# A change to a kernel

A Trainium2 kernel in raw Bass. Each change is traced through the code before it is run; then its result is given, and at the end why.

## The kernel

This version passes the check below.

~~~python
from contextlib import ExitStack
import concourse.bass as bass
from concourse import mybir
ALU = mybir.AluOpType
ACT = mybir.ActivationFunctionType
F32 = mybir.dt.float32
BF16 = mybir.dt.bfloat16
AX_X = mybir.AxisListType.X
P = 128
QMAX = 127.0
SMALLEST_SCALE = 1e-8
MAGIC = 12582912.0
PAD = 4
def adaln_ffn(nc, x, x_blocks, cond_ctx, bias, taps_wide, w_gate_up, w_down, out):
    N, C, L = x.shape
    BLOCK = 4 * PAD
    CI = P // BLOCK
    K = PAD * 2 + 1
    GROUPS = C // CI
    INTER = w_gate_up.shape[0]
    assert N == P and CI == 8 and L == 512
    KT = L // P
    JT = -(-INTER // P)
    TAIL = INTER - (JT - 1) * P
    REACH = BLOCK + 2 * PAD
    BLOCKS = x_blocks.shape[2]
    SPAN = 512 // CI
    SPANS = L // SPAN
    PER_SPAN = SPAN // BLOCK
    LEAST = 16
    LEFT = LEAST - 2 * PAD
    WIDTH = LEFT + REACH
    SLOTS = GROUPS * SPANS
    assert BLOCKS == L // BLOCK + 1 and taps_wide.shape == (CI, C * WIDTH + BLOCK - 1)
    CT = 4
    CHUNK = CT * P
    CHUNKS = C * N // CHUNK
    TPG = CI * P
    with ExitStack() as ctx:
        def sb(name, shape, dt=F32):
            return ctx.enter_context(nc.sbuf_tensor(name, shape, dt))
        def sem(name):
            return ctx.enter_context(nc.semaphore(name))
        xq_t = sb("xq_t", [P, KT, C * N], BF16)
        x_scale_row = sb("x_scale_row", [P, C * N])
        wgu_t = sb("wgu_t", [P, 2, KT, INTER], BF16)
        wd_t = sb("wd_t", [P, JT, L], BF16)
        ACT_TILES = 7
        MAX_A, MAX_B, PLACES = 4, 8, JT + 2
        TOP, RATES = MAX_A, MAX_B
        h_mem = sb("h_mem", [P, 2 * PLACES * CHUNK])
        hq = sb("hq", [P, 2, JT, CHUNK], BF16)
        wd_scale_row = sb("wd_scale_row", [P, L])
        sg_mem = sb("sg_mem", [P, 3 * CHUNK])
        slab0 = sb("slab0", [P, BLOCKS * N])
        down_out = sb("down_out", [P, 2, L])
        xo_mem = sb("xo_mem", [P, CT * L])
        toeplitz = sb("toeplitz", [P, GROUPS, CI, WIDTH])
        ident = sb("ident", [P, P])
        ident_bf = sb("ident_bf", [P, P], BF16)
        cond_ctx_sb = sb("cond_ctx_sb", [P, N + C])
        bias_sb = sb("bias_sb", [P, C])
        shift = sb("shift", [P, C])
        gu_max = sb("gu_max", [P, JT, 2])
        gu_scale = sb("gu_scale", [P, JT, 2])
        gu_inv = sb("gu_inv", [P, JT, 2])
        d_max = sb("d_max", [P, KT])
        d_scale = sb("d_scale", [P, KT])
        d_inv = sb("d_inv", [P, KT])
        y_part = sb("y_part", [P, 2, CI, SPANS // 2])
        y_max = sb("y_max", [P, 2, CI])
        x_scale = sb("x_scale", [P, C])
        x_inv = sb("x_inv", [P, C])
        h_max = sb("h_max", [P, 2, CT])
        h_top = sb("h_top", [P, 2, CT])
        h_scale = sb("h_scale", [P, 2, CT])
        h_inv = sb("h_inv", [P, 2, CT])
        h_rate = sb("h_rate", [P, 2, CT])
        h = [h_mem[:, b * PLACES * CHUNK:(b + 1) * PLACES * CHUNK].rearrange("p (j t) -> p j t", t=CHUNK)
             for b in range(2)]
        slabs = [slab0[:, :].rearrange("p (b n) -> p b n", n=N),
                 h_mem[:, 0:BLOCKS * N].rearrange("p (b n) -> p b n", n=N)]
        y = [h_mem[:, BLOCKS * N + b * CI * L:BLOCKS * N + (b + 1) * CI * L].rearrange("p (c l) -> p c l", c=CI)
             for b in range(2)]
        sg = [sg_mem[:, b * CHUNK:(b + 1) * CHUNK] for b in range(3)]
        hq_words = hq[:, :, :, :].rearrange("p b j t -> p (b j t)").bitcast(F32)
        w_in = hq_words[:, 0:4 * 2 * L].rearrange("p (s m l) -> p s m l", s=4, m=2)
        wd_in = hq_words[:, 0:KT * INTER].rearrange("p (o j) -> p o j", o=KT)
        wq = sg_mem[:, 0:2 * L].bitcast(BF16).rearrange("p (s m l) -> p s m l", s=2, m=2)
        wdq = sg_mem[:, :].bitcast(BF16)[:, 0:INTER]
        yq = xo_mem[:, :].bitcast(BF16).rearrange("p (c l) -> p c l", c=CI)
        xo = xo_mem[:, :].rearrange("p (c l) -> p c l", c=CT)
        banks = [ctx.enter_context(nc.psum_tensor(f"bank{i}", [P, 512], F32)) for i in range(8)]
        conv_bank = banks[0:4]
        w_bank, xq_bank = banks[4:6], banks[6:8]
        gate_bank, up_bank, down_bank = banks[0:3], banks[3:6], banks[6:8]
        def max_bank_of(c):
            return down_bank[0] if isinstance(c, int) and c == 0 else gate_bank[2]
        def rate_bank_of(c):
            return down_bank[1] if isinstance(c, int) and c == 0 else up_bank[2]
        last_bank = [down_bank[0], down_bank[1], gate_bank[0], up_bank[0]]
        last_out = [down_out[:, 0, :], down_out[:, 1, :], sg[0], sg[1]]
        def halves(bank):
            return bank[:, :].bitcast(BF16)
        small_in = sem("small_in")
        taps_in = sem("taps_in")
        first_blocks_in = sem("first_blocks_in")
        slab_in = [[sem(f"slab_in{b}_half{n}") for n in range(2)] for b in range(2)]
        w_tile_in = [sem(f"w_tile_in{s}") for s in range(4)]
        wd_tile_in = [sem(f"wd_tile_in{o}") for o in range(KT)]
        ident_step = sem("ident_step")
        ctx_done = sem("ctx_done")
        shift_ready = sem("shift_ready")
        conv_done = sem("conv_done")
        y_ready = sem("y_ready")
        y_part_ready = sem("y_part_ready")
        y_max_ready = sem("y_max_ready")
        x_scale_ready = sem("x_scale_ready")
        x_inv_ready = sem("x_inv_ready")
        y_rounded = sem("y_rounded")
        yq_ready = sem("yq_ready")
        xq_turned = sem("xq_turned")
        xq_copied = sem("xq_copied")
        gu_max_ready = sem("gu_max_ready")
        gu_scale_ready = sem("gu_scale_ready")
        gu_inv_ready = sem("gu_inv_ready")
        gate_rounded = sem("gate_rounded")
        up_rounded = sem("up_rounded")
        wq_ready = sem("wq_ready")
        w_turned = sem("w_turned")
        w_copied = sem("w_copied")
        d_max_ready = sem("d_max_ready")
        d_scale_ready = sem("d_scale_ready")
        d_inv_ready = sem("d_inv_ready")
        d_rounded = sem("d_rounded")
        wdq_ready = sem("wdq_ready")
        tail_zero = sem("tail_zero")
        gate_done = sem("gate_done")
        up_done = sem("up_done")
        gate_scaled = sem("gate_scaled")
        silu_done = sem("silu_done")
        h_ready = sem("h_ready")
        max_part = sem("max_part")
        max_turned = sem("max_turned")
        h_max_ready = sem("h_max_ready")
        h_step = sem("h_step")
        rate_ready = sem("rate_ready")
        rate_turned = sem("rate_turned")
        rate_row_ready = sem("rate_row_ready")
        h_rated = sem("h_rated")
        h_rounded = sem("h_rounded")
        rounded_seen = sem("rounded_seen")
        hq_ready = sem("hq_ready")
        hq_last_ready = sem("hq_last_ready")
        h_rated_dve = sem("h_rated_dve")
        hq_ready_dve = sem("hq_ready_dve")
        out_ready_dve = sem("out_ready_dve")
        down_done = sem("down_done")
        down_scaled = sem("down_scaled")
        out_ready = sem("out_ready")
        residual_in = [sem(f"residual_in{t}") for t in range(CT)]
        stored = [sem(f"stored{t}") for t in range(CT)]
        GATE_UP_SLOTS = [0, 1, 2, 4, 5, 6, 8, 9, 10, 12, 13]
        DOWN_SLOTS = [17, 20, 23, 26]
        ROUND, CONVERT, TURN, COPY = 1, 2, 4, 5
        def weights_at(slots, q, lag):
            return slots.index(q - lag) if q - lag in slots else None
        ROUND_SLOTS = [[SPANS * (g + 1) + 3 * c // 4 for c in range(CI)] for g in range(GROUPS)]
        def channels_at(q, lag):
            return [(g, c) for g in range(GROUPS) for c in range(CI) if ROUND_SLOTS[g][c] + lag == q]
        XQ_USES = []
        for g in range(GROUPS):
            first = SPANS * (g + 1)
            if g == GROUPS - 1:
                XQ_USES += [(first + 4, "scales of w_down", g, 0)]
            XQ_USES += [(first + 2, "scales", g, 0), (first + 3, "scales", g, 1)]
            XQ_USES += [(first + at, "tokens", g, p) for p, at in enumerate((5, 6, 8, 9))]
        XQ_USES.sort(key=lambda use: use[0])
        XQ_PER_GROUP = 2 + CI // 2
        def xq_uses_at(q, lag):
            return [n for n, use in enumerate(XQ_USES) if use[0] + lag == q]
        W_USES = JT + 2 * KT
        LAST = CHUNKS - 1
        POOL_RATES = [j for j in range(JT) if j % 3 == 0 and j]
        DVE_RATES = [j for j in range(JT) if j not in POOL_RATES]
        ACT_CONVERTS, DVE_CONVERTS = list(range(0, JT, 2)), list(range(1, JT, 2))
        def rows(j):
            return P if j < JT - 1 else TAIL
        def place(j):
            return j + (j >= 4) + (j >= 7)
        block = ctx.enter_context(nc.Block())
        @block.sync
        def _(sp):
            def load_slab(g, n):
                if g >= 2 and not n:
                    sp.wait_ge(conv_done, SPANS * (g - 1))
                half = BLOCKS // 2 + 1
                blocks = slice(half, BLOCKS) if n else slice(0, half)
                sp.dma_start(slabs[g % 2][:, blocks, :], x_blocks[g, :, blocks, :]).then_inc(slab_in[g % 2][n], 16)
            def load_w(j):
                if j >= 4:
                    sp.wait_ge(wq_ready, j - 3)
                r = rows(j)
                sp.dma_start(w_in[0:r, j % 4, :, :], w_gate_up[P * j:P * j + r, :, :]).then_inc(w_tile_in[j % 4], 16)
            first = PER_SPAN * 2 + 1
            sp.dma_start(slabs[0][:, 0:first, :], x_blocks[0, :, 0:first, :]).then_inc(first_blocks_in, 16)
            load_w(0)
            sp.dma_start(slabs[0][:, first:BLOCKS // 2 + 1, :], x_blocks[0, :, first:BLOCKS // 2 + 1, :])\
                .then_inc(slab_in[0][0], 16)
            load_w(1)
            load_w(2)
            load_slab(0, 1)
            load_w(3)
            load_w(4)
            load_slab(1, 0)
            load_w(5)
            load_slab(1, 1)
            load_w(6)
            load_w(7)
            load_slab(2, 0)
            load_w(8)
            load_slab(2, 1)
            load_w(9)
            load_w(10)
            sp.wait_ge(wq_ready, JT)
            for o in range(KT):
                sp.dma_start(wd_in[:, o, :], w_down[P * o:P * (o + 1), :]).then_inc(wd_tile_in[o], 16)
            load_slab(3, 0)
            load_slab(3, 1)
            def load_residual(c, t):
                sp.dma_start(xo[:, t, :], x[:, bass.ds(CT * c + t, 1), :].rearrange("n c l -> n (c l)"))\
                    .then_inc(residual_in[t], 16)
            def store(c, t):
                sp.wait_ge(out_ready, CT * c + t + 1)
                sp.dma_start(out[:, bass.ds(CT * c + t, 1), :].rearrange("n c l -> n (c l)"), xo[:, t, :])\
                    .then_inc(stored[t], 16)
            def stored_then_load(c, t):
                sp.wait_ge(stored[t], 16 * (c + 1))
                load_residual(c + 1, t)
            sp.wait_ge(xq_turned, len(XQ_USES))
            for t in range(CT):
                load_residual(0, t)
            with sp.Fori(0, CHUNKS - 1) as c:
                for t in range(CT):
                    store(c, t)
                    if t:
                        stored_then_load(c, t - 1)
                stored_then_load(c, CT - 1)
            for t in range(CT):
                if t < 2:
                    store(LAST, t)
                else:
                    sp.wait_ge(out_ready_dve, t - 1)
                    sp.dma_start(out[:, CT * LAST + t, :], xo[:, t, :]).then_inc(stored[t], 16)
            for t in range(CT):
                sp.wait_ge(stored[t], 16 * CHUNKS)
        @block.gpsimd
        def _(pool):
            pool.memset(ident[:, :], 0.0).then_inc(ident_step, 1)
            pool.memset(ident_bf[:, :], 0.0).then_inc(ident_step, 1)
            pool.wait_ge(ident_step, 2)
            for m in (ident, ident_bf):
                pool.affine_select(out=m[:, :], in_=m[:, :], compare_op=ALU.not_equal, fill=1.0, base=0,
                                   pattern=[[-1, P]], channel_multiplier=1).then_inc(ident_step, 1)
            def round_gate(j):
                r = rows(j)
                pool.wait_ge(gu_inv_ready, j + 1)
                wj = w_in[0:r, j % 4, 0, :]
                pool.tensor_scalar(wj, wj, gu_inv[0:r, j, 0:1], MAGIC, ALU.mult, ALU.add).then_inc(gate_rounded, 1)
            def convert_gate_up(j):
                r = rows(j)
                pool.wait_ge(gate_rounded, j + 1)
                pool.wait_ge(up_rounded, j + 1)
                if j >= 2:
                    pool.wait_ge(w_turned, j - 1)
                pool.tensor_scalar(wq[0:r, j % 2, :, :], w_in[0:r, j % 4, :, :], -MAGIC, 1.0, ALU.add,
                                   ALU.mult).then_inc(wq_ready, 1)
            def convert_down(o):
                pool.wait_ge(d_rounded, o + 1)
                pool.wait_ge(w_turned, JT + 2 * o)
                pool.tensor_scalar(wdq, wd_in[:, o, :], -MAGIC, 1.0, ALU.add, ALU.mult).then_inc(wdq_ready, 1)
            def convert_y(g, c):
                n = CI * g + c
                pool.wait_ge(y_rounded, n + 1)
                if g:
                    pool.wait_ge(xq_turned, XQ_PER_GROUP * (g - 1) + 2 + c // 2 + 1)
                pool.tensor_scalar(yq[:, c, :], y[g % 2][:, c, :], -MAGIC, 1.0, ALU.add, ALU.mult)\
                    .then_inc(yq_ready, 1)
            for q in range(SLOTS + SPANS):
                for g, c in channels_at(q, 1):
                    convert_y(g, c)
                j = weights_at(GATE_UP_SLOTS, q, CONVERT)
                if j is not None:
                    convert_gate_up(j)
                j = weights_at(GATE_UP_SLOTS, q, ROUND)
                if j is not None:
                    round_gate(j)
                o = weights_at(DOWN_SLOTS, q, CONVERT)
                if o is not None:
                    convert_down(o)
            def add_residual(c, t):
                pool.wait_ge(residual_in[t], 16 * (c + 1))
                pool.wait_ge(down_scaled, CT * c + t + 1)
                pool.tensor_tensor(xo[:, t, :], xo[:, t, :], down_out[:, t % 2, :], ALU.add).then_inc(out_ready, 1)
            def quantise(c, u):
                pool.wait_ge(rate_row_ready, c + 1)
                for j in range(JT):
                    r = rows(j)
                    hj = h[u][0:r, place(j), :]
                    pool.tensor_tensor(hj, hj, h[u][0:r, RATES, :], ALU.mult).then_inc(h_rated, 1)
                    if j == 1 and not (isinstance(c, int) and c < 1):
                        add_residual(c - 1, CT - 1)
                if not (isinstance(c, int) and c < 2):
                    pool.wait_ge(down_done, CT * (c - 1))
                for j in range(ACT_TILES, JT):
                    r = rows(j)
                    pool.wait_ge(h_rounded, JT * c + j + 1)
                    pool.sem_inc(rounded_seen, 1)
                    pool.tensor_scalar(hq[0:r, u, j, :], h[u][0:r, place(j), :], -MAGIC, 1.0, ALU.add,
                                       ALU.mult).then_inc(hq_last_ready, 1)
            def stage(c, u):
                for t in range(CT - 1):
                    add_residual(c - 1, t)
                quantise(c, u)
            quantise(0, 0)
            stage(1, 1)
            with pool.Fori(0, (CHUNKS - 2) // 2 - 1) as k:
                stage(2 * k + 2, 0)
                stage(2 * k + 3, 1)
            stage(LAST - 1, 0)
            for t in range(CT - 1):
                add_residual(LAST - 1, t)
            pool.wait_ge(rate_row_ready, LAST + 1)
            for n, j in enumerate(POOL_RATES):
                hj = h[1][:, place(j), :]
                pool.tensor_tensor(hj, hj, h[1][:, RATES, :], ALU.mult).then_inc(h_rated, 1)
                if n == 0:
                    add_residual(LAST - 1, CT - 1)
            for t in range(2):
                add_residual(LAST, t)
        @block.scalar
        def _(act):
            act.dma_start(toeplitz[:, :, :, :].rearrange("p g c o -> p (g c o)"),
                          bass.AP(taps_wide.tensor, 0, [[taps_wide.shape[1], CI], [1, BLOCK], [1, C * WIDTH]]))\
                .then_inc(taps_in, 16)
            act.dma_start(cond_ctx_sb[:, :], cond_ctx).then_inc(small_in, 16)
            act.dma_start(bias_sb[:, :], bias.partition_broadcast(P)).then_inc(small_in, 16)
            def round_up(j):
                r = rows(j)
                act.wait_ge(gu_inv_ready, j + 1)
                wj = w_in[0:r, j % 4, 1, :]
                act.activation(wj, wj, ACT.Copy, bias=MAGIC, scale=gu_inv[0:r, j, 1:2]).then_inc(up_rounded, 1)
            def round_down(o):
                act.wait_ge(d_inv_ready, o + 1)
                act.activation(wd_in[:, o, :], wd_in[:, o, :], ACT.Copy, bias=MAGIC, scale=d_inv[:, o:o + 1])\
                    .then_inc(d_rounded, 1)
            def round_y(g, c):
                yc = y[g % 2][:, c, :]
                act.wait_ge(x_inv_ready, g + 1)
                act.activation(yc, yc, ACT.Copy, bias=MAGIC, scale=x_inv[:, CI * g + c:CI * g + c + 1])\
                    .then_inc(y_rounded, 1)
            def copy_gate_up(j):
                r = rows(j)
                act.wait_ge(w_turned, j + 1)
                src = halves(w_bank[j % 2]).rearrange("p (m k r) -> p m k r", m=2, k=KT)
                act.activation(wgu_t[:, :, :, P * j:P * j + r].rearrange("p m k r -> p (m k) r"),
                               src[:, :, :, 0:r].rearrange("p m k r -> p (m k) r"), ACT.Copy).then_inc(w_copied, 1)
            def copy_down(o):
                cols = slice(P * o, P * (o + 1))
                n = JT + 2 * o
                act.wait_ge(w_turned, n + 1)
                act.activation(wd_t[:, 0:8, cols],
                               halves(w_bank[n % 2]).rearrange("p (j r) -> p j r", j=8), ACT.Copy).then_inc(w_copied, 1)
                act.wait_ge(w_turned, n + 2)
                rest = halves(w_bank[(n + 1) % 2]).rearrange("p (j r) -> p j r", j=8)
                act.activation(wd_t[:, 8:JT - 1, cols], rest[:, 0:JT - 9, :], ACT.Copy)
                act.activation(wd_t[0:TAIL, JT - 1, cols], rest[0:TAIL, JT - 9, :], ACT.Copy).then_inc(w_copied, 1)
            def copy_xq(n):
                _, kind, g, p = XQ_USES[n]
                act.wait_ge(xq_turned, n + 1)
                bank = xq_bank[n % 2]
                if kind == "scales":
                    at = TPG * g + 512 * p
                    act.activation(x_scale_row[:, at:at + 512], bank[:, :], ACT.Copy).then_inc(xq_copied, 1)
                elif kind == "scales of w_down":
                    act.activation(wd_scale_row[:, :], bank[:, :], ACT.Copy).then_inc(xq_copied, 1)
                else:
                    at = TPG * g + 2 * P * p
                    act.activation(xq_t[:, :, at:at + 2 * P], halves(bank).rearrange("p (k t) -> p k t", k=KT),
                                   ACT.Copy).then_inc(xq_copied, 1)
            for q in range(SLOTS):
                for n in xq_uses_at(q, 1):
                    copy_xq(n)
                j = weights_at(GATE_UP_SLOTS, q, COPY)
                if j is not None:
                    copy_gate_up(j)
                o = weights_at(DOWN_SLOTS, q, COPY)
                if o is not None:
                    copy_down(o)
                for g, c in channels_at(q, 0):
                    round_y(g, c)
                j = weights_at(GATE_UP_SLOTS, q, ROUND)
                if j is not None:
                    round_up(j)
                o = weights_at(DOWN_SLOTS, q, ROUND)
                if o is not None:
                    round_down(o)
            def silu(c, u, j):
                r = rows(j)
                s = sg[j % 3][0:r, :]
                act.wait_ge(gate_scaled, JT * c + j + 1)
                act.activation(s, s, ACT.Silu, scale=gu_scale[0:r, j, 0:1]).then_inc(silu_done, 1)
            def round_h(c, u, j):
                r = rows(j)
                hj = h[u][0:r, place(j), :]
                act.wait_ge(h_rated, JT * c + j + 1)
                act.activation(hj, hj, ACT.Copy, bias=MAGIC).then_inc(h_rounded, 1)
            def convert_h(c, u, j):
                r = rows(j)
                if j == 0 and not (isinstance(c, int) and c < 2):
                    act.wait_ge(down_done, CT * (c - 1))
                act.wait_ge(h_rounded, JT * c + j + 1)
                act.activation(hq[0:r, u, j, :], h[u][0:r, place(j), :], ACT.Copy, bias=-MAGIC).then_inc(hq_ready, 1)
            def copy_rates(c, u):
                act.wait_ge(rate_turned, c + 1)
                act.activation(h[u][:, RATES, :], rate_bank_of(c)[:, :], ACT.Copy).then_inc(rate_row_ready, 1)
            def stage(c, u):
                last = 0
                for j in range(JT):
                    silu(c, u, j)
                    if isinstance(c, int) and c == 1:
                        if j == 4:
                            copy_rates(0, 0)
                        upto = (0, 0, 0, 0, 0, 1, 2, 3, 5, 6, JT)[j]
                    else:
                        upto = min(j + 1 + max(0, (j - 2) // 2), JT)
                    for i in range(last, upto):
                        round_h(c - 1, 1 - u, i)
                        if 0 < i <= ACT_TILES:
                            convert_h(c - 1, 1 - u, i - 1)
                    last = upto
                copy_rates(c, u)
            for j in range(JT):
                silu(0, 0, j)
                for n in xq_uses_at(SLOTS + j, 1):
                    copy_xq(n)
                for g, c in channels_at(SLOTS + j, 0):
                    round_y(g, c)
            stage(1, 1)
            with act.Fori(0, (CHUNKS - 2) // 2) as k:
                stage(2 * k + 2, 0)
                stage(2 * k + 3, 1)
            def convert_last(n, j):
                r = rows(j)
                if n == 0:
                    act.wait_ge(down_done, CT * (LAST - 1))
                act.wait_ge(h_rounded, JT * LAST + j + 1)
                act.activation(hq[0:r, 1, j, :], h[1][0:r, place(j), :], ACT.Copy, bias=-MAGIC).then_inc(hq_ready, 1)
            for j in range(JT):
                r = rows(j)
                if j in POOL_RATES:
                    act.wait_ge(h_rated, JT * LAST + POOL_RATES.index(j) + 1)
                else:
                    act.wait_ge(h_rated_dve, DVE_RATES.index(j) + 1)
                hj = h[1][0:r, place(j), :]
                act.activation(hj, hj, ACT.Copy, bias=MAGIC).then_inc(h_rounded, 1)
                if j in ACT_CONVERTS:
                    convert_last(ACT_CONVERTS.index(j), j)
        @block.vector
        def _(dve):
            def scale_of(top, scale, top_ready, scale_ready, n):
                dve.wait_ge(top_ready, n)
                dve.tensor_scalar(scale, top, 1.0 / QMAX, SMALLEST_SCALE, ALU.mult, ALU.max).then_inc(scale_ready, 1)
            def inverse_of(scale, inv, scale_ready, inv_ready, n):
                dve.wait_ge(scale_ready, n)
                dve.reciprocal(inv, scale).then_inc(inv_ready, 1)
            def weights(q, step):
                if q in GATE_UP_SLOTS:
                    j = GATE_UP_SLOTS.index(q)
                    r = rows(j)
                    if step == 0:
                        dve.wait_ge(w_tile_in[j % 4], 16 * (j // 4 + 1))
                        dve.tensor_reduce(gu_max[0:r, j, :], w_in[0:r, j % 4, :, :], AX_X, ALU.max,
                                          apply_absolute_value=True).then_inc(gu_max_ready, 1)
                    elif step == 1:
                        scale_of(gu_max[0:r, j, :], gu_scale[0:r, j, :], gu_max_ready, gu_scale_ready, j + 1)
                    else:
                        inverse_of(gu_scale[0:r, j, :], gu_inv[0:r, j, :], gu_scale_ready, gu_inv_ready, j + 1)
                elif q in DOWN_SLOTS:
                    o = DOWN_SLOTS.index(q)
                    if step == 0:
                        dve.wait_ge(wd_tile_in[o], 16)
                        dve.tensor_reduce(d_max[:, o:o + 1], wd_in[:, o, :], AX_X, ALU.max,
                                          apply_absolute_value=True).then_inc(d_max_ready, 1)
                    elif step == 1:
                        scale_of(d_max[:, o:o + 1], d_scale[:, o:o + 1], d_max_ready, d_scale_ready, o + 1)
                    else:
                        inverse_of(d_scale[:, o:o + 1], d_inv[:, o:o + 1], d_scale_ready, d_inv_ready, o + 1)
            def add_shift(q):
                g, i = divmod(q, SPANS)
                if i == 0 and g >= 2:
                    dve.wait_ge(yq_ready, CI * (g - 1))
                dve.wait_ge(conv_done, q + 1)
                dve.tensor_tensor(y[g % 2][:, :, SPAN * i:SPAN * (i + 1)],
                                  conv_bank[q % 4][:, :].rearrange("p (c l) -> p c l", c=CI),
                                  shift[:, CI * g:CI * (g + 1)].unsqueeze(2).broadcast_to([P, CI, SPAN]),
                                  ALU.add).then_inc(y_ready, 1)
            def fold_y(q):
                g, i = divmod(q, SPANS)
                dve.wait_ge(y_ready, q + 1)
                dve.tensor_reduce(y_part[:, g % 2, :, i // 2:i // 2 + 1], y[g % 2][:, :, SPAN * (i - 1):SPAN * (i + 1)],
                                  AX_X, ALU.max, apply_absolute_value=True).then_inc(y_part_ready, 1)
                if i == SPANS - 1:
                    cols = slice(CI * g, CI * (g + 1))
                    dve.wait_ge(y_part_ready, SPANS // 2 * (g + 1))
                    dve.tensor_reduce(y_max[:, g % 2, :], y_part[:, g % 2, :, :], AX_X, ALU.max).then_inc(y_max_ready, 1)
                    scale_of(y_max[:, g % 2, :], x_scale[:, cols], y_max_ready, x_scale_ready, g + 1)
                    inverse_of(x_scale[:, cols], x_inv[:, cols], x_scale_ready, x_inv_ready, g + 1)
            for q in range(SLOTS):
                if q == 0:
                    weights(q, 0)
                    dve.wait_ge(small_in, 32)
                    dve.wait_ge(ctx_done, 1)
                    dve.tensor_tensor(shift[:, :], xq_bank[0][:, 0:C], bias_sb[:, :], ALU.add).then_inc(shift_ready, 1)
                    weights(q, 1)
                    dve.wait_ge(shift_ready, 1)
                    weights(q, 2)
                    add_shift(q)
                    continue
                add_shift(q)
                weights(q, 0)
                if q % 2:
                    fold_y(q)
                weights(q, 1)
                weights(q, 2)
            def scale_gate(c, u, j):
                r = rows(j)
                if not (isinstance(c, int) and c == 0 and j < 3):
                    dve.wait_ge(h_ready, JT * c + j - (2 if j > 2 else 1))
                dve.wait_ge(gate_done, JT * c + j + 1)
                dve.tensor_tensor(sg[j % 3][0:r, :], gate_bank[j % 3][0:r, :],
                                  x_scale_row[0:r, bass.ds(c * CHUNK, CHUNK)], ALU.mult).then_inc(gate_scaled, 1)
            def multiply_up(c, u, j):
                r = rows(j)
                dve.wait_ge(up_done, JT * c + j + 1)
                dve.wait_ge(silu_done, JT * c + j + 1)
                dve.scalar_tensor_tensor(h[u][0:r, place(j), :], up_bank[j % 3][0:r, :], gu_scale[0:r, j, 1:2],
                                         sg[j % 3][0:r, :], ALU.mult, ALU.mult).then_inc(h_ready, 1)
            def fold_max(c, u, n, j, first, last, to):
                dve.wait_ge(h_ready, JT * c + j + 1)
                if n:
                    dve.wait_ge(max_part, 3 * c + n)
                dve.tensor_reduce(h[u][:, to, :], h[u][:, first:last + 1, :].rearrange("p j t -> p t j"), AX_X,
                                  ALU.max, apply_absolute_value=True).then_inc(max_part, 1)
            def gate_up_stage(c, u):
                scale_gate(c, u, 0)
                for j in range(1, JT):
                    scale_gate(c, u, j)
                    if j == 1 and not (isinstance(c, int) and c < 2):
                        dve.wait_ge(hq_ready, ACT_TILES * (c - 1))
                        dve.wait_ge(hq_last_ready, (JT - ACT_TILES) * (c - 1))
                    multiply_up(c, u, j - 1)
                    if j == 3 and isinstance(c, int) and c == 1:
                        token_rates(0, 0)
                    if j == 5:
                        fold_max(c, u, 0, 3, 0, MAX_A - 1, MAX_A)
                    if j == 8:
                        fold_max(c, u, 1, 6, MAX_A, MAX_B - 1, MAX_B)
            def last_fold(c, u):
                fold_max(c, u, 2, JT - 1, MAX_B, PLACES - 1, TOP)
            def token_rates(c, u):
                token_scale = x_scale[:, bass.ds(CT * c, CT)]
                dve.wait_ge(max_turned, c + 1)
                dve.tensor_reduce(h_max[:, u, :], max_bank_of(c)[:, :].rearrange("p (t s) -> p t s", t=CT), AX_X,
                                  ALU.max).then_inc(h_max_ready, 1)
                dve.wait_ge(h_max_ready, c + 1)
                dve.tensor_tensor(h_top[:, u, :], h_max[:, u, :], token_scale, ALU.mult).then_inc(h_step, 1)
                dve.wait_ge(h_step, 3 * c + 1)
                dve.tensor_scalar(h_scale[:, u, :], h_top[:, u, :], 1.0 / QMAX, SMALLEST_SCALE, ALU.mult,
                                  ALU.max).then_inc(h_step, 1)
                dve.wait_ge(h_step, 3 * c + 2)
                dve.reciprocal(h_inv[:, u, :], h_scale[:, u, :]).then_inc(h_step, 1)
                dve.wait_ge(h_step, 3 * c + 3)
                dve.tensor_tensor(h_rate[:, u, :], h_inv[:, u, :], token_scale, ALU.mult).then_inc(rate_ready, 1)
            def scale_down(c, u, t):
                if not (isinstance(c, int) and c == 0 and t < 2):
                    dve.wait_ge(out_ready, CT * c + t - 1)
                dve.wait_ge(down_done, CT * c + t + 1)
                dve.scalar_tensor_tensor(down_out[:, t % 2, :], down_bank[t % 2][:, :], h_scale[:, u, t:t + 1],
                                         wd_scale_row[:, :], ALU.mult, ALU.mult).then_inc(down_scaled, 1)
            def stage(c, u):
                gate_up_stage(c, u)
                scale_down(c - 1, 1 - u, 0)
                multiply_up(c, u, JT - 1)
                last_fold(c, u)
                scale_down(c - 1, 1 - u, 1)
                token_rates(c, u)
                for t in range(2, CT):
                    scale_down(c - 1, 1 - u, t)
            dve.wait_ge(yq_ready, CI * (GROUPS - 1))
            dve.wait_ge(w_turned, W_USES)
            for b in range(2):
                dve.memset(h[b][TAIL:P, PLACES - 1, :], 0.0).then_inc(tail_zero, 1)
            dve.wait_ge(tail_zero, 2)
            gate_up_stage(0, 0)
            multiply_up(0, 0, JT - 1)
            last_fold(0, 0)
            dve.wait_ge(yq_ready, CI * GROUPS)
            stage(1, 1)
            with dve.Fori(0, (CHUNKS - 2) // 2) as k:
                stage(2 * k + 2, 0)
                stage(2 * k + 3, 1)
            dve.wait_ge(rate_row_ready, CHUNKS)
            dve.wait_ge(down_done, CT * (LAST - 1))
            def convert_last(n, j):
                r = rows(j)
                dve.wait_ge(h_rounded, JT * LAST + j + 1)
                dve.tensor_scalar(hq[0:r, 1, j, :], h[1][0:r, place(j), :], -MAGIC, 1.0, ALU.add,
                                  ALU.mult).then_inc(hq_ready_dve, 1)
            converted = 0
            for n, j in enumerate(DVE_RATES):
                r = rows(j)
                hj = h[1][0:r, place(j), :]
                dve.tensor_tensor(hj, hj, h[1][0:r, RATES, :], ALU.mult).then_inc(h_rated_dve, 1)
                if converted < len(DVE_CONVERTS) and DVE_CONVERTS[converted] <= j - 3:
                    convert_last(converted, DVE_CONVERTS[converted])
                    converted += 1
            for n in range(converted, len(DVE_CONVERTS)):
                convert_last(n, DVE_CONVERTS[n])
            for t in range(CT):
                if t < 2:
                    dve.wait_ge(out_ready, CT * LAST + t - 1)
                dve.wait_ge(down_done, CT * LAST + t + 1)
                dve.scalar_tensor_tensor(last_out[t], last_bank[t][:, :], h_scale[:, 1, t:t + 1],
                                         wd_scale_row[:, :], ALU.mult, ALU.mult).then_inc(down_scaled, 1)
            for t in range(2, CT):
                dve.wait_ge(down_scaled, CT * LAST + t + 1)
                dve.wait_ge(residual_in[t], 16 * CHUNKS)
                dve.tensor_tensor(xo[:, t, :], xo[:, t, :], last_out[t], ALU.add).then_inc(out_ready_dve, 1)
        @block.tensor
        def _(pe):
            def conv_span(q):
                g, i = divmod(q, SPANS)
                if q == 0:
                    pe.wait_ge(first_blocks_in, 16)
                if q == 2 or (i == 0 and g):
                    pe.wait_ge(slab_in[g % 2][0], 16 * (g // 2 + 1))
                if i == SPANS // 2:
                    pe.wait_ge(slab_in[g % 2][1], 16 * (g // 2 + 1))
                if q >= 4:
                    pe.wait_ge(y_ready, q - 3)
                out_span = conv_bank[q % 4][:, :].rearrange("p (c l) -> p c l", c=CI)
                for b in range(PER_SPAN + 1):
                    first = BLOCK * b - 2 * PAD
                    lo, hi = max(first, 0), min(first + REACH, SPAN)
                    lo = min(lo, SPAN - LEAST)
                    tap = LEFT + lo - first
                    last = pe.matmul(out_span[:, :, lo:hi], slabs[g % 2][:, PER_SPAN * i + b, :],
                                     toeplitz[:, g, :, tap:tap + hi - lo],
                                     start=(b == 0), stop=(b == PER_SPAN), skip_group_check=True)
                last.then_inc(conv_done, 1)
            def turn_gate_up(j):
                r = rows(j)
                pe.wait_ge(wq_ready, j + 1)
                if j >= 2:
                    pe.wait_ge(w_copied, j - 1)
                dst = halves(w_bank[j % 2]).rearrange("p (m k r) -> p m k r", m=2, k=KT)
                for m in range(2):
                    for k in range(KT):
                        last = pe.transpose(dst[:, m, k, 0:r], wq[0:r, j % 2, m, P * k:P * (k + 1)],
                                            ident_bf[0:r, 0:r])
                last.then_inc(w_turned, 1)
            def turn_down(o):
                pe.wait_ge(wdq_ready, o + 1)
                for half, js in enumerate((range(0, 8), range(8, JT))):
                    n = JT + 2 * o + half
                    pe.wait_ge(w_copied, n - 1)
                    dst = halves(w_bank[n % 2]).rearrange("p (j r) -> p j r", j=8)
                    for j in js:
                        r = rows(j)
                        last = pe.transpose(dst[0:r, j - js[0], :], wdq[:, P * j:P * j + r], ident_bf[:, :])
                    last.then_inc(w_turned, 1)
            def spread(bank, column, n):
                for t in range(n):
                    last = pe.transpose(bank[:, P * t:P * (t + 1)], column(t).broadcast_to([P, P]), ident[:, :])
                return last
            def turn_xq(n):
                _, kind, g, p = XQ_USES[n]
                if n >= 2:
                    pe.wait_ge(xq_copied, n - 1)
                bank = xq_bank[n % 2]
                if kind == "scales":
                    pe.wait_ge(x_scale_ready, g + 1)
                    first = CI * g + 4 * p
                    spread(bank, lambda t: x_scale[:, first + t:first + t + 1], 4).then_inc(xq_turned, 1)
                elif kind == "scales of w_down":
                    pe.wait_ge(d_scale_ready, KT)
                    spread(bank, lambda t: d_scale[:, t:t + 1], KT).then_inc(xq_turned, 1)
                else:
                    pe.wait_ge(yq_ready, CI * g + 2 * p + 2)
                    dst = halves(bank).rearrange("p (k c n) -> p k c n", k=KT, c=2)
                    for k in range(KT):
                        for c in range(2):
                            last = pe.transpose(dst[:, k, c, :], yq[:, 2 * p + c, P * k:P * (k + 1)], ident_bf[:, :])
                    last.then_inc(xq_turned, 1)
            pe.wait_ge(taps_in, 16)
            for q in range(SLOTS):
                conv_span(q)
                if q == 1:
                    pe.wait_ge(small_in, 32)
                    pe.matmul(xq_bank[0][:, 0:C], cond_ctx_sb[:, 0:N], cond_ctx_sb[:, N:N + C], start=True, stop=True)\
                        .then_inc(ctx_done, 1)
                    pe.wait_ge(ident_step, 4)
                if q == SPANS:
                    pe.wait_ge(shift_ready, 1)
                j = weights_at(GATE_UP_SLOTS, q, TURN)
                if j is not None:
                    turn_gate_up(j)
                o = weights_at(DOWN_SLOTS, q, TURN)
                if o is not None:
                    turn_down(o)
                for n in xq_uses_at(q, 0):
                    turn_xq(n)
            def gate_up(c, u):
                last_use = [-((JT - 1 - j) % 3) for j in range(3)]
                for j in range(JT):
                    r = rows(j)
                    for m, (bank, done, free) in enumerate(((gate_bank, gate_done, gate_scaled),
                                                            (up_bank, up_done, h_ready))):
                        if not (isinstance(c, int) and c == 0 and j < 3):
                            pe.wait_ge(free, JT * c + (j - 2 if j > 2 else last_use[j]))
                        if j == 2 and not (isinstance(c, int) and c < 2):
                            pe.wait_ge(rate_row_ready if m else h_max_ready, c)
                        if isinstance(c, int) and c == 0 and m and j < 2:
                            if j == 0:
                                pe.wait_ge(y_ready, SLOTS)
                            else:
                                pe.wait_ge(w_copied, W_USES)
                        for k in range(KT):
                            last = pe.matmul(bank[j % 3][0:r, :], wgu_t[:, m, k, P * j:P * j + r],
                                             xq_t[:, k, bass.ds(c * CHUNK, CHUNK)], start=(k == 0), stop=(k == KT - 1))
                        last.then_inc(done, 1)
                    if isinstance(c, int) and c == 0:
                        for n in xq_uses_at(SLOTS + j, 0):
                            turn_xq(n)
                    if isinstance(c, int) and c == 1:
                        if j == 2:
                            pe.wait_ge(xq_copied, len(XQ_USES))
                            turn_max(0, 0)
                        if j == 4:
                            spread_rates(0, 0)
            def turn_max(c, u):
                pe.wait_ge(max_part, 3 * (c + 1))
                for t in range(CT):
                    last = pe.transpose(max_bank_of(c)[:, P * t:P * (t + 1)], h[u][:, TOP, P * t:P * (t + 1)], ident[:, :])
                last.then_inc(max_turned, 1)
            def spread_rates(c, u):
                pe.wait_ge(rate_ready, c + 1)
                spread(rate_bank_of(c), lambda t: h_rate[:, u, t:t + 1], CT).then_inc(rate_turned, 1)
            def down(c, u, t):
                if not (isinstance(c, int) and c == 0 and t < 2):
                    pe.wait_ge(down_scaled, CT * c + t - 1)
                for j in range(JT):
                    r = rows(j)
                    if t == 0:
                        if j < ACT_TILES:
                            pe.wait_ge(hq_ready, ACT_TILES * c + j + 1)
                        else:
                            pe.wait_ge(hq_last_ready, (JT - ACT_TILES) * c + j - ACT_TILES + 1)
                    last = pe.matmul(down_bank[t % 2][:, :], hq[0:r, u, j, P * t:P * (t + 1)], wd_t[0:r, j, :],
                                     start=(j == 0), stop=(j == JT - 1))
                last.then_inc(down_done, 1)
            def stage(c, u):
                gate_up(c, u)
                down(c - 1, 1 - u, 0)
                down(c - 1, 1 - u, 1)
                down(c - 1, 1 - u, 2)
                turn_max(c, u)
                down(c - 1, 1 - u, 3)
                spread_rates(c, u)
            pe.wait_ge(w_copied, JT)
            pe.wait_ge(xq_copied, XQ_PER_GROUP)
            pe.wait_ge(y_ready, SLOTS - 3)
            gate_up(0, 0)
            stage(1, 1)
            with pe.Fori(0, (CHUNKS - 2) // 2) as k:
                stage(2 * k + 2, 0)
                stage(2 * k + 3, 1)
            pe.wait_ge(down_scaled, CT * LAST)
            pe.wait_ge(gate_scaled, JT * CHUNKS)
            pe.wait_ge(h_ready, JT * CHUNKS)
            for j in range(JT):
                r = rows(j)
                if j in ACT_CONVERTS:
                    pe.wait_ge(hq_ready, ACT_TILES * LAST + ACT_CONVERTS.index(j) + 1)
                else:
                    pe.wait_ge(hq_ready_dve, DVE_CONVERTS.index(j) + 1)
                for t in range(CT):
                    product = pe.matmul(last_bank[t][:, :], hq[0:r, 1, j, P * t:P * (t + 1)], wd_t[0:r, j, :],
                                        start=(j == 0), stop=(j == JT - 1), skip_group_check=True)
                    if j == JT - 1:
                        product.then_inc(down_done, 1)
def kernel(x, cond_128, fside_S_0, L0_cond_weight, L0_cond_c_weight, L0_ffn_w_gate, L0_ffn_w_up, L0_ffn_w_down):
    import numpy as np
    import concourse.bacc as bacc
    from concourse.bass_utils import run_bass_kernel_spmd
    n, c, length = np.shape(x)
    ci = np.shape(L0_cond_weight)[1]
    step = 128 // ci
    blocks = length // step + 1
    x_wide = np.zeros((n, c, blocks * step), np.asarray(x).dtype)
    x_wide[:, :, PAD:PAD + length] = x
    x_blocks = np.ascontiguousarray(x_wide.reshape(n, c // ci, ci, blocks, step)[..., ::-1].transpose(1, 2, 4, 3, 0)
                                    .reshape(c // ci, ci * step, blocks, n))
    taps = np.asarray(L0_cond_weight).transpose(1, 0, 2)[:, :, ::-1]
    spaced = np.zeros((ci, c, 2 * step), taps.dtype)
    spaced[:, :, 2 * PAD:2 * PAD + taps.shape[2]] = taps
    taps_wide = np.zeros((ci, c * 2 * step + step - 1), taps.dtype)
    taps_wide[:, step - 1:] = spaced.reshape(ci, -1)
    arrays = {
        "x": np.ascontiguousarray(x),
        "x_blocks": x_blocks,
        "cond_ctx": np.concatenate((np.asarray(cond_128).T, np.asarray(L0_cond_c_weight).T), axis=1),
        "bias": np.ascontiguousarray(fside_S_0),
        "taps_wide": taps_wide,
        "w_gate_up": np.stack((np.asarray(L0_ffn_w_gate), np.asarray(L0_ffn_w_up)), axis=1),
        "w_down": np.ascontiguousarray(L0_ffn_w_down),
    }
    nc = bacc.Bacc("TRN2", target_bir_lowering=False, num_devices=1)
    args = [nc.dram_tensor(n, a.shape, mybir.dt.from_np(a.dtype), kind="ExternalInput").ap() for n, a in arrays.items()]
    out = nc.dram_tensor("out", arrays["x"].shape, F32, kind="ExternalOutput").ap()
    adaln_ffn(nc, *args, out)
    r = run_bass_kernel_spmd(nc, [arrays], core_ids=[0])
    return r.results[0]["out"]
~~~

## The check

Each version is built for the chip and then run in the instruction-level simulator with its race detector on. The run must end, and the outputs must be finite and agree with the reference within bounds. A version can fail by a data race, a semaphore race, a deadlock, NaN or inf, wrong values, a read of memory that it has not written, or a refusal by the build. The simulator fills memory that was never written with NaN and refuses most reads of bytes that still belong to an earlier tile. The race detector takes semaphore waits and drains, with what follows from them, as order. Queue order serves between TensorE's matmuls and transposes, except in the row-tile case below; on another engine it does not order a compute instruction's write after an earlier compute instruction's read, whatever the distance. It also counts as data races, when nothing orders them, two engines on one PSUM bank and 32-partition quadrant, reads included; two matmuls from different row tiles of one tiling mode into one bank and quadrant; and two Pool instructions in which different Q7 cores both read or both write the same 16 partitions, the cores being counted from each operand's start partition. A wait on an engine's compute instruction covers its earlier compute instructions. Most reads of SBUF or PSUM bytes last written under another tensor's name are refused, padding included.

## Change 1, to the kernel above

~~~diff
--- before.py
+++ after.py
@@ -59,6 +59,7 @@
         ident = sb("ident", [P, P])
         ident_bf = sb("ident_bf", [P, P], BF16)
         cond_ctx_sb = sb("cond_ctx_sb", [P, N + C])
+        silu_trial = sb("silu_trial", [P, 1])
         bias_sb = sb("bias_sb", [P, C])
         shift = sb("shift", [P, C])
         gu_max = sb("gu_max", [P, JT, 2])
@@ -160,8 +161,8 @@
         out_ready = sem("out_ready")
         residual_in = [sem(f"residual_in{t}") for t in range(CT)]
         stored = [sem(f"stored{t}") for t in range(CT)]
-        GATE_UP_SLOTS = [0, 1, 2, 4, 5, 6, 8, 9, 10, 12, 13]
-        DOWN_SLOTS = [17, 20, 23, 26]
+        GATE_UP_SLOTS = [0, 2, 3, 4, 6, 7, 8, 10, 11, 12, 14]
+        DOWN_SLOTS = [18, 21, 24, 26]
         ROUND, CONVERT, TURN, COPY = 1, 2, 4, 5
         def weights_at(slots, q, lag):
             return slots.index(q - lag) if q - lag in slots else None
@@ -208,14 +209,14 @@
             sp.dma_start(slabs[0][:, first:BLOCKS // 2 + 1, :], x_blocks[0, :, first:BLOCKS // 2 + 1, :])\
                 .then_inc(slab_in[0][0], 16)
             load_w(1)
+            load_slab(0, 1)
             load_w(2)
-            load_slab(0, 1)
             load_w(3)
             load_w(4)
+            load_w(5)
             load_slab(1, 0)
-            load_w(5)
+            load_w(6)
             load_slab(1, 1)
-            load_w(6)
             load_w(7)
             load_slab(2, 0)
             load_w(8)
@@ -275,6 +276,10 @@
                     pool.wait_ge(w_turned, j - 1)
                 pool.tensor_scalar(wq[0:r, j % 2, :, :], w_in[0:r, j % 4, :, :], -MAGIC, 1.0, ALU.add,
                                    ALU.mult).then_inc(wq_ready, 1)
+            def round_down(o):
+                pool.wait_ge(d_inv_ready, o + 1)
+                pool.tensor_scalar(wd_in[:, o, :], wd_in[:, o, :], d_inv[:, o:o + 1], MAGIC, ALU.mult, ALU.add)\
+                    .then_inc(d_rounded, 1)
             def convert_down(o):
                 pool.wait_ge(d_rounded, o + 1)
                 pool.wait_ge(w_turned, JT + 2 * o)
@@ -286,6 +291,9 @@
                     pool.wait_ge(xq_turned, XQ_PER_GROUP * (g - 1) + 2 + c // 2 + 1)
                 pool.tensor_scalar(yq[:, c, :], y[g % 2][:, c, :], -MAGIC, 1.0, ALU.add, ALU.mult)\
                     .then_inc(yq_ready, 1)
+            def zero_tail(b):
+                pool.wait_ge(yq_ready, CI * (GROUPS - 1 + b))
+                pool.memset(h[b][TAIL:P, PLACES - 1, :], 0.0).then_inc(tail_zero, 1)
             for q in range(SLOTS + SPANS):
                 for g, c in channels_at(q, 1):
                     convert_y(g, c)
@@ -298,6 +306,12 @@
                 o = weights_at(DOWN_SLOTS, q, CONVERT)
                 if o is not None:
                     convert_down(o)
+                o = weights_at(DOWN_SLOTS, q, ROUND)
+                if o is not None:
+                    round_down(o)
+                if q == SLOTS - 1:
+                    zero_tail(0)
+            zero_tail(1)
             def add_residual(c, t):
                 pool.wait_ge(residual_in[t], 16 * (c + 1))
                 pool.wait_ge(down_scaled, CT * c + t + 1)
@@ -345,15 +359,13 @@
                 .then_inc(taps_in, 16)
             act.dma_start(cond_ctx_sb[:, :], cond_ctx).then_inc(small_in, 16)
             act.dma_start(bias_sb[:, :], bias.partition_broadcast(P)).then_inc(small_in, 16)
+            act.wait_ge(small_in, 32)
+            act.activation(silu_trial[:, :], cond_ctx_sb[:, 0:1], ACT.Silu)
             def round_up(j):
                 r = rows(j)
                 act.wait_ge(gu_inv_ready, j + 1)
                 wj = w_in[0:r, j % 4, 1, :]
                 act.activation(wj, wj, ACT.Copy, bias=MAGIC, scale=gu_inv[0:r, j, 1:2]).then_inc(up_rounded, 1)
-            def round_down(o):
-                act.wait_ge(d_inv_ready, o + 1)
-                act.activation(wd_in[:, o, :], wd_in[:, o, :], ACT.Copy, bias=MAGIC, scale=d_inv[:, o:o + 1])\
-                    .then_inc(d_rounded, 1)
             def round_y(g, c):
                 yc = y[g % 2][:, c, :]
                 act.wait_ge(x_inv_ready, g + 1)
@@ -402,9 +414,8 @@
                 j = weights_at(GATE_UP_SLOTS, q, ROUND)
                 if j is not None:
                     round_up(j)
-                o = weights_at(DOWN_SLOTS, q, ROUND)
-                if o is not None:
-                    round_down(o)
+            for n in xq_uses_at(SLOTS, 1):
+                copy_xq(n)
             def silu(c, u, j):
                 r = rows(j)
                 s = sg[j % 3][0:r, :]
@@ -429,9 +440,9 @@
                 for j in range(JT):
                     silu(c, u, j)
                     if isinstance(c, int) and c == 1:
-                        if j == 4:
+                        if j == 3:
                             copy_rates(0, 0)
-                        upto = (0, 0, 0, 0, 0, 1, 2, 3, 5, 6, JT)[j]
+                        upto = (0, 0, 0, 0, 1, 2, 4, 6, 8, 9, JT)[j]
                     else:
                         upto = min(j + 1 + max(0, (j - 2) // 2), JT)
                     for i in range(last, upto):
@@ -442,10 +453,10 @@
                 copy_rates(c, u)
             for j in range(JT):
                 silu(0, 0, j)
-                for n in xq_uses_at(SLOTS + j, 1):
-                    copy_xq(n)
                 for g, c in channels_at(SLOTS + j, 0):
                     round_y(g, c)
+                for n in xq_uses_at(SLOTS + j, 0):
+                    copy_xq(n)
             stage(1, 1)
             with act.Fori(0, (CHUNKS - 2) // 2) as k:
                 stage(2 * k + 2, 0)
@@ -560,13 +571,14 @@
                         dve.wait_ge(hq_ready, ACT_TILES * (c - 1))
                         dve.wait_ge(hq_last_ready, (JT - ACT_TILES) * (c - 1))
                     multiply_up(c, u, j - 1)
-                    if j == 3 and isinstance(c, int) and c == 1:
+                    if j == 2 and isinstance(c, int) and c == 1:
                         token_rates(0, 0)
                     if j == 5:
                         fold_max(c, u, 0, 3, 0, MAX_A - 1, MAX_A)
                     if j == 8:
                         fold_max(c, u, 1, 6, MAX_A, MAX_B - 1, MAX_B)
             def last_fold(c, u):
+                dve.wait_ge(tail_zero, 2 if not isinstance(c, int) or c else 1)
                 fold_max(c, u, 2, JT - 1, MAX_B, PLACES - 1, TOP)
             def token_rates(c, u):
                 token_scale = x_scale[:, bass.ds(CT * c, CT)]
@@ -599,9 +611,6 @@
                     scale_down(c - 1, 1 - u, t)
             dve.wait_ge(yq_ready, CI * (GROUPS - 1))
             dve.wait_ge(w_turned, W_USES)
-            for b in range(2):
-                dve.memset(h[b][TAIL:P, PLACES - 1, :], 0.0).then_inc(tail_zero, 1)
-            dve.wait_ge(tail_zero, 2)
             gate_up_stage(0, 0)
             multiply_up(0, 0, JT - 1)
             last_fold(0, 0)
@@ -744,10 +753,10 @@
                         for n in xq_uses_at(SLOTS + j, 0):
                             turn_xq(n)
                     if isinstance(c, int) and c == 1:
-                        if j == 2:
+                        if j == 1:
                             pe.wait_ge(xq_copied, len(XQ_USES))
                             turn_max(0, 0)
-                        if j == 4:
+                        if j == 3:
                             spread_rates(0, 0)
             def turn_max(c, u):
                 pe.wait_ge(max_part, 3 * (c + 1))
~~~

### Trace

1. The hunks in order.
- New SBUF tensor `silu_trial` [128, 1].
- `GATE_UP_SLOTS` and `DOWN_SLOTS` move later; all four compute queues use them.
- SP: `load_slab(0, 1)` moves before `load_w(2)`; `load_w(5)` and `load_w(6)` move ahead of the slab 1 halves.
- Pool gains `round_down` (`wd_in`, `d_inv`, `d_rounded`) and `zero_tail` (`h[b][TAIL:P, 12, :]`, `yq_ready`, `tail_zero`).
- ACT gains a trial Silu, loses `round_down`, copies the slot-31 xq use early; `copy_rates(0, 0)` moves to j == 3 with a new `upto`; `copy_xq` uses lag 0 after `round_y`.
- DVE: `token_rates(0, 0)` at j == 2; `last_fold` waits on `tail_zero`; two memsets and `wait_ge(tail_zero, 2)` go.
- PE: `turn_max(0, 0)` at j == 1, `spread_rates(0, 0)` at j == 3.

2. Constants. SPANS = 8, PER_SPAN = 4, BLOCKS = 33, JT = 11 (eleven slots), PLACES = 13. Four slabs are loaded, so GROUPS = 4, C = 32, SLOTS = 32, CHUNKS = 8, W_USES = 19. INTER is not printed, so TAIL is unknown. `ROUND_SLOTS[g]` = 8(g+1) + (0,0,1,2,3,3,4,5). XQ_USES by slot: n0..n3 = 10, 11, 13, 14; n4 = 16, n5 = 17; group 1 at 18, 19, 21, 22, 24, 25 (n6..n11); group 2 at 26, 27, 29, 30, 32, 33 (n12..n15, n16, n17); group 3: n18 = 34, n19 = 35, n20 = 36 (w_down scales), n21..n24 = 37, 38, 40, 41.

3. Trial Silu. It reads `cond_ctx_sb` after `small_in` reaches 32, which counts both DMAs. `silu_trial` has no reader. Closed.

4. Gate/up pipeline. Tile j at slot s: DVE at s, round s+1, convert s+2, turn s+4, copy s+5. Pool runs convert before round within a slot. Convert j waits `w_turned` j-1 (turn of j-2). Gaps from j-2 to j are at least 2 slots, for example j = 3 (slot 4, convert at 6) needs turn 1 at slot 6, which needs `wq_ready` 2, given at slot 4. Turn j needs copy j-2 at s(j-2)+5 ≤ s(j)+4, true. All dependencies point to earlier or acyclic same-slot work.

5. SP order. `load_w(4)` waits convert 0 (slot 2), `load_w(5)` convert 1 (slot 4), which needs only DVE slot 2 and conv span 2. Then slab 1 first half. `load_w(6)` waits convert 2 (slot 5), needing turn 0 at PE slot 4, and span 4 needs `slab_in[0][1]`, already issued. `load_w(7)` needs convert 3 (slot 6). `load_slab(2, 0)` waits `conv_done` 8, slab 0 work only. `load_w(8)` needs convert 4 (slot 8): DVE slot 6, PE slot 7. `load_w(10)` needs convert 6 (Pool slot 10): DVE slot 8, span 8, slab 1 issued. `wq_ready` 11 comes at Pool slot 16, needing turn 8 at PE slot 15. Pool's `convert_y(0, c)` up to slot 14 needs ACT rounds, which come after copies of PE slots up to 12. No cycle arises.

6. Down pipeline. o = 0..3 at 18, 21, 24, 26; round on Pool at 19, 22, 25, 27; convert 20, 23, 26, 28; turn 22, 25, 28, 30; copy 23, 26, 29, 31. Convert o waits `w_turned` 11+2o: o = 1 needs turn 0 (PE 22); o = 3 at Pool slot 28 needs 17, the turn of o = 2 at PE slot 28. PE slot 28 needs span 28 (`y_ready` 25) and `wdq_ready` 3 from Pool 26; its second half waits `w_copied` 15, copy_down(1) at ACT 26. Earlier Pool work of slot 28, `convert_y(2, 4)` and `(2, 5)`, waits `xq_turned` 6+2+2+1 = 11 (n10, slot 24). Satisfied. DVE slot 18 blocks on `wd_tile_in[0]`, issued after Pool slot 16. `add_shift(24)` waits `yq_ready` 16, at Pool slot 22.

7. Does Pool's `round_down` race? It waits `d_inv_ready` o+1, which covers DVE's earlier reduce of `wd_in[:, o]`. `convert_down` waits `d_rounded`. Both operands start at partition 0. Neighbouring Pool instructions touch other bytes. `wdq` is rewritten only after `w_turned`.

8. `zero_tail(0)`. `h[0]` place 12 is columns 6144..6655 of `h_mem`. Slab 1 is 0..4223, `y[0]` is 4224..8319, so it overlaps `y[0]` channels 3 and 4, holding group 2. It waits `yq_ready` 24, all group 2 converts (Pool slot 30), which follow ACT's rounds and DVE's folds. `zero_tail(1)`: `h[1]` starts at 6656, place 12 is 12800..13311, past `y[1]` (8320..12415). It waits `yq_ready` 32, given earlier on the same queue at slot 38.

9. Concurrent writers: `multiply_up(0, 0, 10)` writes rows 0:TAIL of place 12, the memset rows TAIL:128, which are disjoint. `last_fold(0, 0)` waits `tail_zero` 1, later ones 2. Can different increments meet value 1? The second memset follows a wait on `yq_ready` 32, raised by Pool converts issued after the first memset, and a wait on an engine's compute instruction covers its earlier compute instructions. Ordered. The memset has one operand starting at TAIL; its neighbours are separated by those `yq_ready` waits. The wait before it covers all prior Pool work, convert_down(3) at slot 28 included. The following `convert_y(3, 0)` writes `yq` and reads `y[1]`, unwaited: core k writes partitions 16k from 0, while the memset's cores count from TAIL. The check counts two Pool instructions whose different cores both write the same 16 partitions; whether the bytes must overlap is not stated in the Trainium skill. These bytes differ, but this remains a risk, as does a Pool start partition at TAIL.

10. ACT copy coverage. The main loop copies uses at slots ≤ 30; `xq_uses_at(32, 1)` is slot 31, empty; the tail loop copies slots 32..42. All 25 are copied in order. At j, the copy waits PE's turn after gate_up(0, j). j = 0: n16 needs `yq_ready` 22. j = 2: n18 needs `x_scale_ready` 4 (DVE slot 31). j = 5: `round_y(3, 7)` then n21. j = 9: n24 needs `yq_ready` 32 from that round. PE's gate_up(0, j) needs `h_ready` j-2, from silu j-3, already done. No cycle.

11. Chunk 1 handshake. PE j = 1: waits `xq_copied` 25 and `max_part` 3, turns into `down_bank[0]`, the xq bank. `max_part` 3 needs `tail_zero` 1, from Pool slot 31. DVE `token_rates` at j = 2 follows `scale_gate(1, 2)`, needing `gate_done` 14 from PE j = 2, after `turn_max`, which is fine. PE j = 3 waits `gate_scaled` 12 and `h_ready` 12, then `rate_ready` 1. ACT copies after silu 3, needing `gate_scaled` 15, which DVE issues after `token_rates`. Satisfied.

12. New `upto` reaches 11, rounding each index once, with converts 0..6. Rounds wait `h_rated`, raised by Pool `quantise(0, 0)` after `zero_tail(1)` and `rate_row_ready` 1. `h[0]` RATES (4096..4607) is written after PE's `turn_max`, which follows fold 2's read through `max_part` 3.

13. Weighing. No certain fault turned up. The riskiest new access is the Pool memset over `y[0]` at partition TAIL, closed by `pool.wait_ge(yq_ready, CI * (GROUPS - 1 + b))` and by `wait_ge(tail_zero, ...)` in `last_fold`; the core-offset rule or the start partition leaves some doubt. The forecast is a pass.

Verdict before the run: it passes the check (chance of passing: 66 in 100).

### Result

The version failed with a data race.

~~~text
RaceCondition: Serialization hazard (Pool instruction with Q7 core 0 writing SBUF partitions 96-111 then Pool instruction with Q7 core 6 writing SBUF partitions 96-111): the earlier instruction is Pool instruction #64 and engine Pool is only synchronized with Pool instructions through #63 when the current instruction issues; two Q7 cores both reading, or both writing, the same 16 SBUF partitions at the same time can corrupt data and hang the Pool engine (seen on trn2 hardware). Make the Pool engine wait for the earlier instruction's completion before it issues the current one.
Earlier instruction:
I-340 :  PL Memset wait:S[yq_ready]>=24 out=[dt.float32@h_mem_set+1284096:[[13312, 32], [1, 512]]] mode=Const constant=0  update:S[tail_zero]++1
Current instruction:
I-343 :  PL TensorScalarPtr wait:S[xq_turned]>=15 out=[dt.bfloat16@xo_mem_set:[[4096, 128], [1, 512]]] in=[dt.float32@h_mem_set+8320:[[13312, 128], [1, 512]], -12582912, 1] op0=AluOpType.add reverse0=False op1=AluOpType.mult reverse1=False apply_transpose=False is_tensor_scalar_addr=False is_scalar_tensor_tensor=False is_tensor_tensor_scan=False negate_second_output=False  update:S[yq_ready]++1
~~~

## Trying a fix

Step 9 found this: instruction #64 is `zero_tail(0)`'s memset, I-343 is `convert_y(3, 0)`, and its wait `xq_turned` >= 15 leaves Pool at #63. `zero_tail(1)` before `quantise(0, 0)` has the same slip. A `tail_zero` wait inside `zero_tail` mends both.

~~~diff
--- before.py
+++ after.py
@@ -295,4 +295,5 @@
                 pool.wait_ge(yq_ready, CI * (GROUPS - 1 + b))
                 pool.memset(h[b][TAIL:P, PLACES - 1, :], 0.0).then_inc(tail_zero, 1)
+                pool.wait_ge(tail_zero, b + 1)
             for q in range(SLOTS + SPANS):
                 for g, c in channels_at(q, 1):
~~~

Pool now waits for each memset's own increment, 1 and then 2, before `convert_y(3, 0)` or the first multiply of `quantise(0, 0)` can issue. The `yq_ready` waits already separate the memsets from earlier Pool work. The new waits depend on nothing further, so they cannot close a cycle. The remaining risk is a fault in the moved slots or the chunk 1 handshake that the race hid; none shows in the code, so a pass is likely. Chance of passing: 86 in 100.

The patched version passed the check.

The pass confirms that Pool's wait on its own memset closes the reported race; the patched version was not run on a chip. It is a cure, not a quieting. It gives up only the overlap of each memset with the Pool instruction after it, and keeps the whole change. The run did not test the wait after the second memset alone, so the hazard before `quantise(0, 0)` rests on the code.

## Why change 1 failed

The rule comes from the check: two unordered Pool instructions in which different Q7 cores, counted from each operand's start partition, both read or both write the same 16 partitions race, whatever the bytes. Before the change the tail memsets ran on DVE, and the Pool operands all started at partition 0, so each core kept its own partitions.

On a chip, the message says that such a pair can corrupt data and hang the Pool engine, as seen on trn2 hardware.

The trace in hindsight. Step 9 found the pair and did not follow it through. It set "These bytes differ" against the risk, which left a byte condition open. The check's wording names only the same 16 partitions, with cores counted from the start partition. The message has the memset's core 0 on partitions 96-111, so `TAIL` is 96, and an operand starting at 0 reaches those partitions with core 6.

"its neighbours are separated by those `yq_ready` waits" is false for the instruction after each memset: the wait before a memset orders only earlier Pool work. Step 13 repeated the error by closing the risk with that wait and with DVE's `tail_zero` wait, which does not hold Pool. Its other doubt, a Pool start partition at TAIL, stands in the patched version too, which passes.

The "slot-31 xq use" of step 1 does not exist, as step 10 itself finds. Steps 8 and 11, on the bytes of the memsets and the chunk 1 handshake, hold.

To carry over. When a change puts on Pool an instruction whose operand starts at another partition than its neighbours' operands, count the Q7 cores from each start. Where different cores both read or both write the same 16 partitions, check that a wait or an explicit drain on Pool covers the earlier instruction's completion, a wait directly or through another engine's semaphore. Disjoint bytes do not satisfy the check, nor does another engine's wait that no later wait on Pool follows from.
